# A change to a kernel

A Trainium2 kernel in Tile for eight cores. Each change is traced through the code before it is run; then its result is given, and at the end why.

## The inputs

From the reference program:

~~~python
kernel_name = 'mk_seq_postln_d1_jaxref_r8_bfee4a'
_drawn_inputs = setup_float32
def setup_float32(seed: int=0):
    np.random.seed(seed)
    _w = jnp.asarray
    def _L0_attn_setup():
        import jax, jax.numpy as jnp
        import numpy as np
        B, L, D, H = (2, 256, 128, 16)
        C = D // H
        SCALE = 1.0 / np.sqrt(D).astype(np.float32)
        key = jax.random.key(0)
        ks = jax.random.split(key, 5)
        return {'x': jax.random.normal(ks[0], (B, L, D), dtype=jnp.float32), 'w_qkv': jax.random.normal(ks[1], (3 * D, D), dtype=jnp.float32) * (1.0 / np.sqrt(D)), 'b_qkv': jax.random.normal(ks[2], (3 * D,), dtype=jnp.float32) * 0.02, 'w_o': jax.random.normal(ks[3], (D, D), dtype=jnp.float32) * (1.0 / np.sqrt(D)), 'b_o': jax.random.normal(ks[4], (D,), dtype=jnp.float32) * 0.02}
    _L0_attn_in = _L0_attn_setup()
    def _L0_ffn_setup():
        import jax, jax.numpy as jnp
        import numpy as np
        NUM_EXPERTS = 8
        N_EMBD = 128
        D_FF = 4 * N_EMBD
        B, S = (4, 256)
        key = jax.random.key(0)
        ks = jax.random.split(key, 6)
        x = jax.random.normal(ks[0], (B, S, N_EMBD), dtype=jnp.float32)
        gate_w = jax.random.normal(ks[1], (N_EMBD, NUM_EXPERTS), dtype=jnp.float32) * 0.02
        w1 = jax.random.normal(ks[2], (NUM_EXPERTS, N_EMBD, D_FF), dtype=jnp.float32) * 0.02
        b1 = jnp.zeros((NUM_EXPERTS, D_FF), dtype=jnp.float32)
        w2 = jax.random.normal(ks[3], (NUM_EXPERTS, D_FF, N_EMBD), dtype=jnp.float32) * 0.02
        b2 = jnp.zeros((NUM_EXPERTS, N_EMBD), dtype=jnp.float32)
        return {'x': x, 'gate_w': gate_w, 'w1': w1, 'b1': b1, 'w2': w2, 'b2': b2}
    _L0_ffn_in = _L0_ffn_setup()
    _d = {'L0_attn_x': _L0_attn_in['x'], 'L0_attn_w_qkv': _L0_attn_in['w_qkv'], 'L0_attn_b_qkv': _L0_attn_in['b_qkv'], 'L0_attn_w_o': _L0_attn_in['w_o'], 'L0_attn_b_o': _L0_attn_in['b_o'], 'L0_ffn_gate_w': _L0_ffn_in['gate_w'], 'L0_ffn_w1': _L0_ffn_in['w1'], 'L0_ffn_b1': _L0_ffn_in['b1'], 'L0_ffn_w2': _L0_ffn_in['w2'], 'L0_ffn_b2': _L0_ffn_in['b2']}
    _x0 = _d['L0_attn_x']
    _d['L0_attn_x'] = jax.random.normal(jax.random.fold_in(jax.random.key(0), 1), (8, 512, 128), dtype=_x0.dtype)
    del _x0
    return _d
def setup_float32(seed=0):
    import zlib
    import numpy as np
    out = dict(_drawn_inputs(seed))
    spreads = {'L0_ffn_b1': (0.0, 0.8), 'L0_ffn_b2': (0.0, 0.477)}
    factors = {'L0_attn_b_qkv': 4.89,
     'L0_attn_b_o': 5.421,
     'L0_ffn_gate_w': 3.068,
     'L0_ffn_w1': 6.179,
     'L0_ffn_w2': 5.617}
    for name, (base, spread) in spreads.items():
        noise = np.random.default_rng([zlib.crc32(name.encode()), seed]).standard_normal(out[name].shape)
        drawn = base * np.exp(spread * noise) if base else spread * noise
        out[name] = jnp.asarray(drawn.astype(out[name].dtype))
    for name, factor in factors.items():
        out[name] = (out[name] * factor).astype(out[name].dtype)
    return out
def setup_inputs():
    return {k: jnp.asarray(v).astype(jnp.bfloat16) for k, v in setup_float32(0).items()}
~~~

## The kernel

This version passes the check below.

~~~python
import numpy as np
import concourse.bass as bass
import concourse.tile as tile
from concourse import mybir
from concourse.libnrt import get_dma_mask_from_physical, PhysicalAddress, ArmIdentity
BF = mybir.dt.bfloat16
F16 = mybir.dt.float16
F32 = mybir.dt.float32
I32 = mybir.dt.int32
U32 = mybir.dt.uint32
AF = mybir.ActivationFunctionType
OP = mybir.AluOpType
AX = mybir.AxisListType
ET = mybir.EngineType
SCALE = float(1.0 / np.sqrt(128.0))
EPS = 1e-5
CAP = 96
NS = 3
CAPB = 64
SAFE = 36.0
def input_shard_spec():
    return {"L0_attn_x": (("core_a", "core_b", "hbm"), None, None)}
def phys_of(arm, logical):
    for k in range(128):
        a = ArmIdentity(arm.node_id_4 * 128 + k, n=512 if arm.node_id_4 else 128)
        if a.logical == logical:
            return k
    raise AssertionError
def kernel(tc, ins, outs):
    nc = tc.nc
    out = outs[0]
    x = ins["L0_attn_x"]
    wqkv, bqkv = ins["L0_attn_w_qkv"], ins["L0_attn_b_qkv"]
    wo, bo = ins["L0_attn_w_o"], ins["L0_attn_b_o"]
    gw, w1, b1, w2, b2 = (ins["L0_ffn_" + k] for k in ("gate_w", "w1", "b1", "w2", "b2"))
    ar = np.arange(128)
    cf = np.zeros((128, 3 * 128 + 4 + 8 + 8 + 8 + 4), np.float32)
    cf[:, 0:128] = np.eye(128)
    cf[:, 128:256] = ar[:, None] < ar[None, :]
    cf[:, 256:384] = (ar[:, None] // 8) == (ar[None, :] // 8)
    for i in range(4):
        cf[:, 384 + i] = ((ar // 8) % 4 == i)
    for e in range(8):
        cf[:, 388 + e] = ar + CAP * e
        cf[0, 396 + e] = CAP * e
        cf[0, 404 + e] = CAPB * e
    for b in range(4):
        cf[:, 412 + b] = ar + 128 * b
    cf_d = nc.inline_tensor(cf, name="constf")
    from contextlib import ExitStack
    with ExitStack() as st:
        P1 = st.enter_context(tc.tile_pool(name="p1", bufs=1))
        PW = st.enter_context(tc.tile_pool(name="pw", bufs=3))
        PP = st.enter_context(tc.tile_pool(name="pp", bufs=8))
        psS = st.enter_context(tc.tile_pool(name="psS", bufs=2, space=bass.MemoryType.PSUM))
        psN = st.enter_context(tc.tile_pool(name="psN", bufs=2, space=bass.MemoryType.PSUM))
        psM = st.enter_context(tc.tile_pool(name="psM", bufs=2, space=bass.MemoryType.PSUM))
        nc.scalar.preload_act_table_set("natural_log_exp_and_others")
        def T(shape, dt, name):
            return P1.tile(shape, dt, name=name)
        x_sb = T([128, 4, 128], BF, "x_sb")
        nc.sync.dma_start(out=x_sb[:], in_=x[0].rearrange("(p t) d -> p t d", p=128))
        wq_sb = T([128, 3, 128], BF, "wq_sb")
        nc.scalar.dma_start(out=wq_sb[:], in_=wqkv[:, :].rearrange("(t p) d -> p t d", p=128))
        bq_sb = T([128, 3], BF, "bq_sb")
        nc.sync.dma_start(out=bq_sb[:], in_=bqkv[:].rearrange("(t p) -> p t", p=128))
        cst = T([128, 416], F32, "cst")
        nc.sync.dma_start(out=cst[:], in_=cf_d[:, :])
        wo_sb = T([128, 128], BF, "wo_sb")
        nc.sync.dma_start(out=wo_sb[:], in_=wo[:, :])
        gw_sb = T([128, 8], BF, "gw_sb")
        nc.sync.dma_start(out=gw_sb[:], in_=gw[:, :])
        w1_sb = T([128, 8, 512], BF, "w1_sb")
        w10 = T([128, 8, 512], BF, "w10")
        nc.sync.dma_start(out=w1_sb[:], in_=w1[:, :, :].rearrange("e p f -> p e f"))
        nc.sync.dma_start(out=w10[:], in_=w1[:, 0:1, :].rearrange("e o f -> o e f").broadcast_to([128, 8, 512]))
        bo_sb = T([128, 1], BF, "bo_sb")
        nc.sync.dma_start(out=bo_sb[:], in_=bo[:].rearrange("(e o) -> e o", o=1))
        w1p = T([128, 8, 512], BF, "w1p")
        w2_sb = T([128, 8, 4, 128], BF, "w2_sb")
        b2_sb = T([8, 128], BF, "b2_sb")
        b2r = T([1, 8, 128], BF, "b2r")
        iof = T([128, 128], F32, "iof")
        idb = T([128, 128], BF, "idb")
        z32 = T([128, 512], BF, "z32")
        onz = T([128, 4, 32], BF, "onz")
        vz = T([128, 4, 4, 128], BF, "vz")
        mhalf = T([128, 2], F32, "mhalf")
        ebase = T([128, 8], F32, "ebase")
        onesb = T([128, 128], BF, "onesb")
        ones16 = T([128, 128], F16, "ones16")
        onr = T([128, 128], BF, "onr")
        iota8 = T([128, 8], U32, "iota8")
        iosl = T([128, 8 * CAP], F16, "iosl")
        sid = T([128, 8, 128], F16, "sid")
        sidB = T([128, 4, 128], F16, "sidB")
        posB = T([128, 128], F16, "posB")
        land = T([128, 8, 4, 128], BF, "land")
        bqf = T([128, 3], F32, "bqf")
        def transp(dst, srcs, copy, pool=None, tag="m"):
            ps = (pool or psM).tile([128, 512], BF, name="ps_t", tag=tag)
            for n, s in enumerate(srcs):
                nc.tensor.transpose(ps[:, n * 128:(n + 1) * 128], s, idb[:])
            copy(dst, ps[:, 0:128 * len(srcs)])
        x1b = T([128, 5, 128], BF, "x1b")
        xT = T([128, 512], BF, "xT")
        wT = T([128, 384], BF, "wT")
        qT = T([128, 512], BF, "qT")
        kT = T([128, 512], BF, "kT")
        kTm = T([128, 4, 512], BF, "kTm")
        def proj(k):
            ps = psM.tile([128, 512], F32, name="ps_q", tag="m")
            nc.tensor.matmul(ps[:], lhsT=wT[:, k * 128:(k + 1) * 128], rhs=xT[:], start=True, stop=True)
            return ps
        with tc.manual_schedule(engines={ET.Activation, ET.PE, ET.DVE, ET.Pool}):
            nc.gpsimd.iota(iof[:], pattern=[[1, 128]], base=0, channel_multiplier=-1, allow_small_or_imprecise_dtypes=True)
            nc.vector.memset(z32[:], 0.0)
            nc.vector.tensor_scalar(idb[:], iof[:], 0.0, None, op0=OP.is_equal)
            warm = psS.tile([128, 2, 512], F32, name="S")
            for k in range(8):
                nc.tensor.matmul(warm[:, k % 2, :], lhsT=z32[:, 0:128], rhs=z32[:], start=True, stop=True)
            nc.gpsimd.memset(vz[:].rearrange("p a b c -> p (a b c)").bitcast(U32), 0)
            nc.gpsimd.tensor_copy(bqf[:], bq_sb[:])
            nc.vector.memset(onz[:], 0.0)
            for i in range(4):
                nc.vector.memset(onz[:, i, 8 * i:8 * i + 8], 1.0)
            nc.vector.memset(mhalf[:], -0.5)
            nc.vector.memset(ebase[:], float(np.e))
            nc.vector.memset(onesb[:], 1.0)
            nc.vector.memset(ones16[:], 1.0)
            nc.vector.memset(x1b[:, :, 0:1], 1.0)
            nc.vector.memset(onr[:], 0.0)
            nc.vector.memset(onr[0:1, :], 1.0)
            nc.vector.memset(onr[32:33, :], 1.0)
            transp(xT[:], [x_sb[:, t, :] for t in range(4)], nc.vector.tensor_copy, psN, "nd")
            transp(wT[:, 128:256], [wq_sb[:, 1, :]], nc.scalar.copy)
            transp(wT[:, 0:128], [wq_sb[:, 0, :]], nc.scalar.copy, psN, "nd")
            psk = proj(1)
            psq = proj(0)
            nc.vector.tensor_scalar(kTm[:, 0, :], psk[:], bqf[:, 1:2], cst[:, 384:385], op0=OP.add, op1=OP.mult)
            nc.scalar.activation(qT[:], psq[:], AF.Identity, bias=bqf[:, 0:1])
            nc.scalar.activation(kT[:], psk[:], AF.Identity, bias=bqf[:, 1:2])
            transp(wT[:, 256:384], [wq_sb[:, 2, :]], nc.vector.tensor_copy)
        nc.sync.dma_start(out=w2_sb[:], in_=w2[:, :, :].rearrange("e (c p) d -> p e c d", p=128))
        nc.sync.dma_start(out=b2_sb[:], in_=b2[:, :])
        nc.sync.dma_start(out=b2r[:], in_=b2[:, :].rearrange("(o e) d -> o e d", o=1))
        def keep_warm(nd, n, first=False):
            for k in range(n):
                nc.tensor.matmul(nd[:, 256:512], lhsT=z32[:, 0:128], rhs=z32[:, 0:256], start=first, stop=first,
                                 skip_group_check=True)
        def v_proj():
            psv = psM.tile([128, 512], F32, name="ps_v", tag="m")
            for mc in range(4):
                sl = slice(mc * 128, (mc + 1) * 128)
                nc.tensor.matmul(psv[:, sl], lhsT=xT[:, sl], rhs=wT[:, 256:384], start=True, stop=True)
            for i in range(4):
                src = psv[:].rearrange("p (m j c) -> p m j c", m=4, j=4)[:, :, :, 8 * i:8 * i + 8]
                dst = vz[:, i].rearrange("p m (j c) -> p m j c", j=4)[:, :, :, 8 * i:8 * i + 8]
                nc.vector.tensor_copy(dst, src)
                if i < 3:
                    nc.vector.tensor_scalar(kTm[:, i + 1, :], kT[:], cst[:, 385 + i:386 + i], None, op0=OP.mult)
        WG = T([128, 136], BF, "WG")
        WGl = T([128, 8], BF, "WGl")
        XG = T([128, 136], BF, "XG")
        brow = T([128, 136], BF, "brow")
        csn = T([128, 8], F32, "csn")
        trib = T([128, 128], BF, "trib")
        blkb = T([128, 128], BF, "blkb")
        id16 = T([128, 128], F16, "id16")
        baser = T([128, 2, 8], BF, "baser")
        flag = T([128, 1], I32, "flag")
        fb = T([128, 1], F32, "fb")
        sq = T([128, 2, 512], BF, "sq")
        mm = T([128, 2], F32, "mm")
        bd = T([128, 1], F32, "bd")
        def pool_w1(es):
            for e in es:
                nc.gpsimd.tensor_tensor(w1p[:, e, :], w1_sb[:, e, :], w10[:, e, :], op=OP.subtract)
        def pool_a():
            nc.gpsimd.memset(brow[:], 0.0)
            nc.gpsimd.tensor_scalar(XG[:, 0:128], cst[:, 0:128], 2.0, None, op0=OP.mult)
            nc.gpsimd.tensor_scalar(XG[:, 128:136], gw_sb[:], 2.0, None, op0=OP.mult)
            nc.gpsimd.iota(iota8[:], pattern=[[1, 8]], base=0, channel_multiplier=0, allow_small_or_imprecise_dtypes=True)
            nc.gpsimd.iota(iosl[:], pattern=[[1, 8 * CAP]], base=0, channel_multiplier=0, allow_small_or_imprecise_dtypes=True)
            nc.gpsimd.iota(sid[:], pattern=[[CAP, 8], [0, 128]], base=0, channel_multiplier=1, allow_small_or_imprecise_dtypes=True)
            nc.gpsimd.iota(sidB[:], pattern=[[128, 4], [0, 128]], base=0, channel_multiplier=1, allow_small_or_imprecise_dtypes=True)
            nc.gpsimd.tensor_copy(trib[:], cst[:, 128:256])
            nc.gpsimd.tensor_copy(baser[:].rearrange("p a b -> p (a b)"), cst[:, 396:412])
            nc.gpsimd.tensor_copy(id16[:], cst[:, 0:128])
            nc.gpsimd.tensor_copy(blkb[:], cst[:, 256:384])
            nc.gpsimd.tensor_tensor(sq[:, 0, :], qT[:], qT[:], op=OP.mult)
            nc.gpsimd.tensor_tensor(sq[:, 1, :], kT[:], kT[:], op=OP.mult)
            pool_w1(range(6))
        def pool_b():
            pool_w1(range(6, 8))
            nc.sync.dma_start(out=w1p[0:1], in_=b1[:, :].rearrange("(o e) f -> o e f", o=1))
        def pool_c():
            nc.gpsimd.memset(land[:].rearrange("p a b c -> p (a b c)").bitcast(U32), 0)
        def derived_a():
            transp(WG[:, 0:128], [wo_sb[:]], nc.vector.tensor_copy)
            psg = psM.tile([128, 16], F32, name="ps_wg", tag="m")
            nc.tensor.matmul(psg[:, 0:8], lhsT=wo_sb[:], rhs=gw_sb[:], start=True, stop=True)
            nc.tensor.matmul(psg[:, 8:16], lhsT=onesb[:], rhs=gw_sb[:], start=True, stop=True)
            nc.vector.tensor_copy(WG[:, 128:136], psg[:, 0:8])
            nc.vector.tensor_tensor(WGl[:], psg[:, 0:8], WG[:, 128:136], op=OP.subtract)
            nc.vector.tensor_scalar(csn[:], psg[:, 8:16], -1.0, None, op0=OP.mult)
        def derived_b():
            psb = psM.tile([1, 136], F32, name="ps_br", tag="m")
            kw = dict(skip_group_check=True)
            nc.tensor.matmul(psb[:, 0:128], lhsT=bo_sb[:], rhs=idb[:], start=True, stop=False, **kw)
            nc.tensor.matmul(psb[:, 128:136], lhsT=bo_sb[:], rhs=gw_sb[:], start=False, stop=False, **kw)
            nc.tensor.matmul(psb[:, 128:136], lhsT=bq_sb[:, 2:3], rhs=WGl[:], start=False, stop=False, **kw)
            nc.tensor.matmul(psb[:], lhsT=bq_sb[:, 2:3], rhs=WG[:], start=False, stop=True, **kw)
            nc.vector.tensor_copy(brow[0:1, :], psb[:])
            nc.vector.tensor_tensor(brow[32:33, :], psb[:], brow[0:1, :], op=OP.subtract)
        def guard(n):
            ps = psM.tile([128, 512], F32, name="ps_bd", tag="m")
            nc.tensor.matmul(ps[:], lhsT=blkb[:], rhs=sq[:, n, :], start=True, stop=True)
            nc.vector.tensor_reduce(mm[:, n:n + 1], ps[:], axis=AX.X, op=OP.max)
            if n == 1:
                nc.vector.tensor_tensor(bd[:], mm[:, 0:1], mm[:, 1:2], op=OP.mult)
        def guard_diag():
            db = T([128, 128], BF, "db")
            nc.vector.tensor_scalar(db[:], idb[:], bd[:], None, op0=OP.mult)
            return db
        def guard_flag(db):
            ps2 = psM.tile([128, 128], F32, name="ps_bd2", tag="m")
            nc.tensor.matmul(ps2[:], lhsT=onesb[:], rhs=db[:], start=True, stop=True)
            bm = T([128, 1], F32, "bm")
            nc.vector.tensor_reduce(bm[:], ps2[:], axis=AX.X, op=OP.max)
            nc.vector.tensor_scalar(fb[:], bm[:], (SAFE / SCALE) ** 2, None, op0=OP.is_gt)
        headsT = T([128, 512], BF, "headsT")
        x1 = T([128, 5, 128], F32, "x1")
        pw_ = T([128, 5], F32, "pw_")
        oh = T([128, 5, 8], BF, "oh")
        yo = T([128, 4, 128], BF, "yo")
        perm = T([128, NS, 8 * CAP], BF, "perm")
        posT = T([128, NS * 128], F16, "posT")
        permB = T([128, 512], BF, "permB")
        permTB = T([128, 4, 128], BF, "permTB")
        xsB = T([128, 512], BF, "xsB")
        ysB = T([128, 4, 128], BF, "ysB")
        def qk(u):
            c, i, jp = u // 8, (u // 2) % 4, u % 2
            S = psS.tile([128, 2, 512], F32, name="S")
            for mc in range(4):
                for hh in range(2):
                    r = slice(32 * (2 * jp + hh), 32 * (2 * jp + hh) + 32)
                    nc.tensor.matmul(S[:, hh, mc * 128:(mc + 1) * 128], lhsT=kTm[r, i, mc * 128:(mc + 1) * 128],
                                     rhs=qT[r, c * 128:(c + 1) * 128], start=True, stop=True,
                                     tile_position=(32 * (2 * jp + hh), 0))
            pt = PP.tile([128, 2, 512], BF, name="pt")
            nc.scalar.activation(pt[:], S[:], AF.Exp, scale=SCALE)
            return pt
        def av(nd, i, pts):
            kw = dict(skip_group_check=True)
            for mc in range(4):
                for dn in range(2):
                    for j in range(4):
                        r = slice(32 * j, 32 * j + 32)
                        nc.tensor.matmul(nd[r, dn * 128:(dn + 1) * 128],
                                         lhsT=onz[:, i, :] if dn else vz[:, i, mc, r],
                                         rhs=pts[j // 2][:, j % 2, mc * 128:(mc + 1) * 128],
                                         start=(i == 0 and mc == 0 and dn == 0), stop=(i == 3 and mc == 3),
                                         tile_position=(0, 32 * j), **kw)
        def norm_rc(nd):
            rc = PW.tile([128, 128], F32, name="rc")
            nc.vector.reciprocal(rc[:], nd[:, 128:256])
            return rc
        def norm_mul(t, nd, rc):
            nc.vector.tensor_tensor(headsT[:, t * 128:(t + 1) * 128], nd[:, 0:128], rc[:], op=OP.mult)
        def z_mm(t, xt=None, ht=None, pool=None, tag="m"):
            sl = slice(t * 128, (t + 1) * 128)
            xt = xT[:, sl] if xt is None else xt
            ht = headsT[:, sl] if ht is None else ht
            pz = (pool or psM).tile([128, 136], F32, name="ps_z", tag=tag)
            kw = dict(skip_group_check=True)
            nc.tensor.matmul(pz[:], lhsT=xt, rhs=XG[:], start=True, stop=False, **kw)
            nc.tensor.matmul(pz[:], lhsT=onr[:], rhs=brow[:], start=False, stop=False, **kw)
            nc.tensor.matmul(pz[:, 128:136], lhsT=ht, rhs=WGl[:], start=False, stop=False, **kw)
            nc.tensor.matmul(pz[:], lhsT=ht, rhs=WG[:], start=False, stop=True, **kw)
            return pz
        def ln_stats(src, mv=None, rs=None):
            bs = PW.tile([128, 6], F32, name="bs")
            nc.vector.bn_stats(bs[:], src)
            mv = PW.tile([128, 2], F32, name="mv") if mv is None else mv
            nc.vector.bn_aggr(mv[:], bs[:])
            ve = PW.tile([128, 1], F32, name="ve")
            nc.vector.tensor_scalar(ve[:], mv[:, 1:2], EPS, None, op0=OP.add)
            rs = PW.tile([128, 1], F32, name="rs") if rs is None else rs
            nc.gpsimd.tensor_tensor(rs[:], ve[:], mhalf[:, 0:1], op=OP.pow)
            return mv, rs
        def onehot(t, pz, mv):
            L = PW.tile([128, 8], F32, name="L")
            nc.vector.scalar_tensor_tensor(L[:], csn[:], mv[:, 0:1], pz[:, 128:136], op0=OP.mult, op1=OP.add)
            mx = PW.tile([128, 8], F32, name="mx")
            nc.vector.max(mx[:], L[:])
            ix = PW.tile([128, 8], U32, name="ix")
            nc.vector.max_index(ix[:], mx[:], L[:])
            nc.vector.tensor_tensor(oh[:, t, :], iota8[:], ix[:, 0:1].broadcast_to([128, 8]), op=OP.is_equal)
            return L, mx
        def x1_out(t, pz, mv, rs, which):
            dst, lo = (x1b, 1) if which == 0 else (x1, 0)
            nc.vector.tensor_scalar(dst[:, t, lo:128], pz[:, lo:128], mv[:, 0:1], rs[:], op0=OP.subtract, op1=OP.mult)
        def prob_pow(L, mx, rs):
            Ls = PW.tile([128, 8], F32, name="Ls")
            nc.vector.tensor_scalar(Ls[:], L[:], mx[:, 0:1], rs[:], op0=OP.subtract, op1=OP.mult)
            ex = PW.tile([128, 8], F32, name="ex")
            nc.gpsimd.tensor_tensor(ex[:], ebase[:], Ls[:], op=OP.pow)
            return ex
        def prob_sum(t, ex):
            sm = PW.tile([128, 1], F32, name="sm")
            nc.vector.reduce_sum(sm[:], ex[:], axis=AX.X)
            nc.vector.reciprocal(pw_[:, t:t + 1], sm[:])
        def post_dve(t, pz):
            mv, rs = ln_stats(pz[:, 0:128])
            L, mx = onehot(t, pz, mv)
            x1_out(t, pz, mv, rs, 0)
            x1_out(t, pz, mv, rs, 1)
            return prob_pow(L, mx, rs)
        def rank_mm(t):
            pk = psM.tile([128, 8], F32, name="ps_k", tag="m")
            nc.tensor.matmul(pk[:], lhsT=onr[:], rhs=baser[:, t // NS, :], start=True, stop=False)
            for tt in range(t % NS):
                nc.tensor.matmul(pk[:], lhsT=onesb[:], rhs=oh[:, tt, :], start=False, stop=False)
            nc.tensor.matmul(pk[:], lhsT=trib[:], rhs=oh[:, t, :], start=False, stop=True)
            return pk
        def rank_dve(t, pk):
            jk = PW.tile([128, 8], F32, name="jk")
            pos = PW.tile([128, 1], F32, name="pos")
            nc.vector.scalar_tensor_tensor(jk[:], pk[:], 1.0, oh[:, t, :], op0=OP.mult, op1=OP.mult, accum_out=pos[:])
            if t < NS:
                nc.vector.tensor_scalar(perm[:, t, :], iosl[:], pos[:], None, op0=OP.is_equal)
            else:
                nc.vector.tensor_scalar(permB[:], iosl[:, 0:512], pos[:], None, op0=OP.is_equal)
            dp = PW.tile([128, 128], F16, name="dp")
            nc.vector.tensor_scalar(dp[:], id16[:], pos[:], None, op0=OP.mult)
            return dp
        def pos_mm(dp):
            pp = psM.tile([128, 128], F32, name="ps_p", tag="m")
            nc.tensor.matmul(pp[:], lhsT=ones16[:], rhs=dp[:], start=True, stop=True)
            return pp
        def pos_bc(t, pp):
            sl = slice(t * 128, (t + 1) * 128)
            nc.vector.tensor_copy(posT[:, sl], pp[:])
        def build_permT(t):
            sl = slice(128 * t, 128 * t + 128)
            pb = posT[0:CAP, sl].rearrange("p (o n) -> p o n", o=1).broadcast_to([CAP, 8, 128])
            nc.vector.tensor_tensor(permT[0:CAP, :, sl], pb, sid[0:CAP], op=OP.is_equal)
        xs = T([128, 8 * CAP], BF, "xs")
        permT = T([128, 8, NS * 128], BF, "permT")
        H = 4 * CAP
        def gather_mm(h):
            ps = psM.tile([128, H], F32, name="ps_g", tag="m")
            for t in range(NS):
                nc.tensor.matmul(ps[:], lhsT=x1b[:, t, :], rhs=perm[:, t, h * H:(h + 1) * H],
                                 start=(t == 0), stop=(t == NS - 1))
            return ps
        def gather_ev(h, ps):
            nc.scalar.copy(xs[:, h * H:(h + 1) * H], ps[:])
        def count_mm(ts):
            ps = psM.tile([128, 8], F32, name="ps_c", tag="m")
            for t in ts:
                nc.tensor.matmul(ps[:], lhsT=onesb[:], rhs=oh[:, t, :], start=(t == ts[0]), stop=(t == ts[-1]))
            return ps
        fb2 = T([128, 1], F32, "fb2")
        def overflow(ps, cap, prev, dst):
            cm = PW.tile([128, 1], F32, name="cm")
            nc.vector.tensor_reduce(cm[:], ps[:], axis=AX.X, op=OP.max)
            nc.vector.tensor_scalar(dst[:], cm[:], float(cap), prev[:], op0=OP.is_gt, op1=OP.max)
        def gather_b():
            ps = psM.tile([128, 512], F32, name="ps_g", tag="m")
            nc.tensor.matmul(ps[:], lhsT=x1b[:, 3, :], rhs=permB[:], start=True, stop=True)
            for k in range(2):
                sl = slice(256 * k, 256 * k + 256)
                nc.vector.tensor_copy(xsB[:, sl], ps[:, sl])
        def permT_b(dp):
            pp = psM.tile([128, 128], F32, name="ps_p", tag="m")
            nc.tensor.matmul(pp[:], lhsT=ones16[:], rhs=dp[:], start=True, stop=True)
            nc.vector.tensor_copy(posB[:], pp[:])
            pb = posB[:].rearrange("p (o n) -> p o n", o=1).broadcast_to([128, 4, 128])
            nc.vector.tensor_tensor(permTB[:], pb, sidB[:], op=OP.is_equal)
        def ffn1_b(k):
            S = psS.tile([128, 2, 512], F32, name="S")
            for e in range(4):
                for c in range(4):
                    o = (e % 2) * 256 + c * 64
                    nc.tensor.matmul(S[:, e // 2, o:o + 64], lhsT=w1p[:, 4 * k + e, c * 128:(c + 1) * 128],
                                     rhs=xsB[:, (4 * k + e) * 64:(4 * k + e) * 64 + 64], start=True, stop=True)
            h = PP.tile([128, 2, 512], BF, name="pt")
            nc.scalar.activation(h[:], S[:], AF.Gelu)
            return h
        def ffn2_b(ps, k, h):
            for q in range(2):
                r = slice(64 * q, 64 * q + 64)
                nc.tensor.matmul(ps[r, :, :], lhsT=onesb[0:1, 0:64], rhs=b2r[0:1, 4 * k + q:4 * k + 4:2, :],
                                 start=True, stop=False, tile_position=(0, 64 * q), skip_group_check=True)
            for e in range(4):
                q = 64 * (e % 2)
                for c in range(4):
                    o = (e % 2) * 256 + c * 64
                    nc.tensor.matmul(ps[q:q + 64, e // 2, :], lhsT=h[:, e // 2, o:o + 64],
                                     rhs=w2_sb[:, 4 * k + e, c, :], start=False, stop=(c == 3),
                                     tile_position=(0, q), skip_group_check=True)
            nc.vector.tensor_copy(ysB[:, 2 * k:2 * k + 2, :], ps[:])
        def combine_b(ps):
            for b in range(4):
                nc.tensor.matmul(ps, lhsT=permTB[:, b, :], rhs=ysB[:, b, :], start=(b == 0), stop=(b == 3))
            nc.vector.scalar_tensor_tensor(acc3[:], ps, pw_[:, 3:4], x1[:, 3, :], op0=OP.mult, op1=OP.add)
        hs = T([128, 8, 4, CAP], BF, "hs")
        def ffn1_sparse(e2):
            S = psS.tile([128, 2, 512], F32, name="S")
            for k in range(2):
                e = 2 * e2 + k
                for c in range(4):
                    nc.tensor.matmul(S[:, k, c * CAP:(c + 1) * CAP], lhsT=w1p[:, e, c * 128:(c + 1) * 128],
                                     rhs=xs[:, e * CAP:(e + 1) * CAP], start=True, stop=True)
            nc.scalar.activation(hs[:, 2 * e2:2 * e2 + 2].rearrange("p a b c -> p a (b c)"), S[:, :, 0:4 * CAP], AF.Gelu)
        ysb = T([128, 8, 128], BF, "ysb")
        def ffn2_sparse_mm(ps, h, ks):
            if ks[0] == 0:
                nc.tensor.matmul(ps[0:CAP].rearrange("p a b -> p (a b)"), lhsT=onesb[0:1, 0:CAP],
                                 rhs=b2r[0:1, 4 * h:4 * h + 4, :].rearrange("p a b -> p (a b)"), start=True, stop=False,
                                 skip_group_check=True)
            for k in ks:
                e = 4 * h + k
                for c in range(4):
                    nc.tensor.matmul(ps[0:CAP, k, :], lhsT=hs[:, e, c, :], rhs=w2_sb[:, e, c, :],
                                     start=False, stop=(c == 3), skip_group_check=True)
        def ffn2_sparse_ev(ps, h, copy):
            copy(ysb[0:CAP, 4 * h:4 * h + 4, :], ps[0:CAP])
        def combine_ps():
            return psS.tile([128, 2, 512], F32, name="S")
        def combine_mm(t, ps):
            for e in range(8):
                nc.tensor.matmul(ps, lhsT=permT[0:CAP, e, t * 128:(t + 1) * 128], rhs=ysb[0:CAP, e, :],
                                 start=(e == 0), stop=(e == 7))
            return ps
        def combine_acc(t, ps):
            a = PW.tile([128, 128], F32, name="acc_s")
            nc.vector.scalar_tensor_tensor(a[:], ps, pw_[:, t:t + 1], x1[:, t, :], op0=OP.mult, op1=OP.add)
            return a
        def ln_group(accs):
            n = len(accs)
            mv = PW.tile([128, n, 2], F32, name="mvg")
            bs = [PW.tile([128, 6], F32, name="bs") for _ in accs]
            for k, a in enumerate(accs):
                nc.vector.bn_stats(bs[k][:], a[:])
            for k in range(n):
                nc.vector.bn_aggr(mv[:, k, :], bs[k][:])
            ve = PW.tile([128, n], F32, name="veg")
            nc.vector.tensor_scalar(ve[:], mv[:, :, 1], EPS, None, op0=OP.add)
            rs = PW.tile([128, n], F32, name="rsg")
            nc.gpsimd.tensor_tensor(rs[:], ve[:], mhalf[:, 0:n], op=OP.pow)
            return [(mv[:, k, :], rs[:, k:k + 1]) for k in range(n)]
        def final_out(dst, a, mv, rs, eng=None):
            (eng or nc.vector).tensor_scalar(dst, a[:], mv[:, 0:1], rs, op0=OP.subtract, op1=OP.mult)
        x1T = T([128, 128], BF, "x1T")
        def x1_transpose(t):
            ps = psM.tile([128, 128], BF, name="ps_xt", tag="m")
            nc.tensor.transpose(ps[:], x1b[:, t, :], idb[:])
            nc.vector.tensor_copy(x1T[:], ps[:])
        def ffn1_dense(e2):
            S = psS.tile([128, 2, 512], F32, name="S")
            for k in range(2):
                e = e2 * 2 + k
                for c in range(4):
                    nc.tensor.matmul(S[:, k, c * 128:(c + 1) * 128], lhsT=w1p[:, e, c * 128:(c + 1) * 128],
                                     rhs=x1T[:], start=True, stop=True)
            h = PP.tile([128, 2, 512], BF, name="pt")
            nc.scalar.activation(h[:], S[:], AF.Gelu)
            return h
        acc3 = T([128, 128], F32, "acc3")
        mv3 = T([128, 2], F32, "mv3")
        rs3 = T([128, 1], F32, "rs3")
        def dense_init(t):
            G = PW.tile([128, 8], F32, name="G")
            nc.vector.tensor_scalar(G[:], oh[:, t, :], pw_[:, t:t + 1], None, op0=OP.mult)
            psg = psM.tile([8, 128], F32, name="ps_gt", tag="m")
            nc.tensor.transpose(psg[:], G[:], cst[:, 0:128])
            GT = PW.tile([8, 128], BF, name="GT")
            nc.vector.tensor_copy(GT[:], psg[:])
            psb = psM.tile([128, 128], F32, name="ps_b", tag="m")
            nc.tensor.matmul(psb[:], lhsT=GT[:], rhs=b2_sb[:], start=True, stop=True)
            acc = acc3
            nc.vector.tensor_tensor(acc[:], psb[:], x1[:, t, :], op=OP.add)
            return G, acc
        def ffn2_dense_mm(e2, h):
            psy = psM.tile([128, 2, 128], F32, name="ps_y", tag="m")
            for k in range(2):
                for c in range(4):
                    nc.tensor.matmul(psy[:, k, :], lhsT=h[:, k, c * 128:(c + 1) * 128], rhs=w2_sb[:, 2 * e2 + k, c, :],
                                     start=(c == 0), stop=(c == 3))
            return psy
        def ffn2_dense_acc(e2, psy, G, acc):
            for k in range(2):
                e = 2 * e2 + k
                nc.vector.scalar_tensor_tensor(acc[:], psy[:, k, :], G[:, e:e + 1], acc[:], op0=OP.mult, op1=OP.add)
        def ffn2_dense(e2, h, G, acc):
            ffn2_dense_acc(e2, ffn2_dense_mm(e2, h), G, acc)
        def exact_tile(t):
            qf = T([128, 128], BF, "qf")
            nc.vector.tensor_copy(qf[:], qT[:, bass.ds(t * 128, 128)])
            xf = T([128, 128], BF, "xf")
            nc.vector.tensor_copy(xf[:], xT[:, bass.ds(t * 128, 128)])
            ph = psM.tile([128, 128], F32, name="ps_h", tag="m")
            for j in range(4):
                for i in range(4):
                    r = slice(32 * j, 32 * j + 32)
                    d0 = 32 * j + 8 * i
                    S = psS.tile([128, 2, 512], F32, name="S")
                    nc.tensor.matmul(S[:, 0, :], lhsT=qf[r, :], rhs=kTm[r, i, :], start=True, stop=True,
                                     tile_position=(32 * j, 0))
                    m = PW.tile([128, 1], F32, name="em")
                    nc.vector.reduce_max(m[:], S[:, 0, :], axis=AX.X)
                    nm = PW.tile([128, 1], F32, name="enm")
                    nc.vector.tensor_scalar(nm[:], m[:], -SCALE, None, op0=OP.mult)
                    pe = PP.tile([128, 2, 512], BF, name="pt")
                    dn = PW.tile([128, 1], F32, name="edn")
                    nc.scalar.activation(pe[:, 0, :], S[:, 0, :], AF.Exp, bias=nm[:], scale=SCALE, accum_out=dn[:])
                    rd = PW.tile([128, 1], F32, name="erd")
                    nc.vector.reciprocal(rd[:], dn[:])
                    nc.vector.tensor_scalar(pe[:, 0, :], pe[:, 0, :], rd[:], None, op0=OP.mult)
                    pst = psM.tile([128, 512], BF, name="ps_et", tag="m")
                    for mc in range(4):
                        nc.tensor.transpose(pst[:, mc * 128:(mc + 1) * 128], pe[:, 0, mc * 128:(mc + 1) * 128], idb[:])
                    nc.vector.tensor_copy(pe[:, 1, :], pst[:])
                    for mc in range(4):
                        nc.tensor.matmul(ph[:, d0:d0 + 8], lhsT=pe[:, 1, mc * 128:(mc + 1) * 128],
                                         rhs=vz[:, i, mc, d0:d0 + 8], start=(mc == 0), stop=(mc == 3))
            hb = PW.tile([128, 128], BF, name="hb")
            nc.vector.tensor_copy(hb[:], ph[:])
            hf = T([128, 128], BF, "hf")
            transp(hf[:], [hb[:]], nc.vector.tensor_copy)
            prob_sum(4, post_dve(4, z_mm(4, xf[:], hf[:])))
            x1_transpose(4)
            G, acc = dense_init(4)
            for e2 in range(4):
                ffn2_dense(e2, ffn1_dense(e2), G, acc)
            yt = T([128, 128], BF, "yt")
            ln_stats(acc[:], mv3, rs3)
            final_out(yt[:], acc, mv3, rs3[:])
            nc.vector.tensor_copy(yo[:, bass.ds(t, 1), :].rearrange("p o d -> p (o d)"), yt[:])
        def exact_all():
            with tc.For_i(0, 4, 1) as t:
                exact_tile(t)
        with tc.manual_schedule(engines={ET.Activation, ET.PE, ET.DVE, ET.Pool}):
            nds, ex, dp = {}, {}, {}
            def new_nd(c):
                nds[c] = psN.tile([128, 512], F32, name="nd", tag="nd")
                return nds[c]
            pts = {0: qk(0), 1: qk(1)}
            pool_a()
            v_proj()
            keep_warm(new_nd(0), 6, True)
            def attn_qk(u):
                if u < 32:
                    pts[u] = qk(u)
            def attn_av(P):
                c, i = P // 4, P % 4
                av(nds[c], i, (pts.pop(2 * P), pts.pop(2 * P + 1)))
            warm_n = {0: 4, 2: 0, 3: 0}
            for P in range(15):
                c, i = P // 4 - 1, P % 4
                attn_qk(2 * P + 2)
                if i == 0 and P > 0:
                    new_nd(P // 4)
                if P == 1:
                    derived_b()
                if P in (2, 3):
                    guard(P - 2)
                if P == 5:
                    guard_flag(db)
                if c >= 0 and i == 2:
                    dp[c] = rank_dve(c, rank_mm(c))
                    prob_sum(c, ex[c])
                if c >= 0 and i == 3:
                    pos_bc(c, pos_mm(dp[c]))
                keep_warm(nds[P // 4], warm_n.get(P, 2), i == 0)
                attn_qk(2 * P + 3)
                attn_av(P)
                if P == 0:
                    derived_a()
                if i == 3:
                    norm_mul(P // 4, nds[P // 4], norm_rc(nds[P // 4]))
                if c >= 0 and i == 0:
                    ex[c] = post_dve(c, z_mm(c))
                    if c == 0:
                        pool_b()
                    if c == 1:
                        pool_c()
                if P in (9, 13):
                    build_permT(c - 1)
                if P == 3:
                    db = guard_diag()
            attn_av(15)
            rc3 = norm_rc(nds[3])
            gather_ev(0, gather_mm(0))
            gather_ev(1, gather_mm(1))
            norm_mul(3, nds[3], rc3)
            pp2 = pos_mm(dp[2])
            cn = count_mm(range(NS))
            pz = z_mm(3, None, None, psN, "nd")
            pos_bc(2, pp2)
            overflow(cn, CAP, fb, fb2)
            ffn1_sparse(0)
            ffn1_sparse(1)
            mv, rs = ln_stats(pz[:, 0:128])
            L, mx = onehot(3, pz, mv)
            x1_out(3, pz, mv, rs, 0)
            ffn1_sparse(2)
            ys0 = psN.tile([128, 4, 128], F32, name="ps_ys", tag="nd")
            ffn2_sparse_mm(ys0, 0, (0, 1))
            dpB = rank_dve(3, rank_mm(3))
            ffn1_sparse(3)
            gather_b()
            ex3 = prob_pow(L, mx, rs)
            x1_out(3, pz, mv, rs, 1)
            ffn2_sparse_mm(ys0, 0, (2, 3))
            hB = [ffn1_b(0)]
            ffn2_sparse_ev(ys0, 0, nc.scalar.copy)
            hB.append(ffn1_b(1))
            permT_b(dpB)
            build_permT(2)
            ys1 = psN.tile([128, 4, 128], F32, name="ps_ys", tag="nd")
            ffn2_sparse_mm(ys1, 1, (0, 1, 2, 3))
            overflow(count_mm([3]), CAPB, fb2, flag)
            ffn2_sparse_ev(ys1, 1, nc.scalar.copy)
            ffn2_b(psM.tile([128, 2, 128], F32, name="ps_y3", tag="m"), 0, hB[0])
            prob_sum(3, ex3)
            ffn2_b(psM.tile([128, 2, 128], F32, name="ps_y3", tag="m"), 1, hB[1])
            cb0 = combine_ps()
            a0 = combine_acc(0, combine_mm(0, cb0[:, 0, 0:128]))
            a1 = combine_acc(1, combine_mm(1, cb0[:, 1, 0:128]))
            f0, f1 = ln_group([a0, a1])
            cb1 = combine_ps()
            combine_mm(2, cb1[:, 1, 0:128])
            combine_b(cb1[:, 0, 0:128])
            a2 = combine_acc(2, cb1[:, 1, 0:128])
            f2 = ln_stats(a2[:])
            final_out(yo[:, 0, :], a0, *f0, nc.gpsimd)
            final_out(yo[:, 1, :], a1, *f1)
            ln_stats(acc3[:], mv3, rs3)
            final_out(yo[:, 2, :], a2, f2[0], f2[1][:])
            rv = nc.values_load(flag[0:1, 0:1], min_val=0, max_val=1, skip_runtime_bounds_check_because="0 or 1 by is_gt")
            with tc.If(rv > 0, preferred_fallthrough_block=False):
                exact_all()
            final_out(yo[:, 3, :], acc3, mv3, rs3[:])
        with tc.collective(replica_groups=[list(range(8))], shared_outs=[land[:]], sems=1) as cc:
            (sem,) = cc.sems
            for arm in tc.SwitchCoreId([ET.Pool], n=128):
                rank = arm.logical % 8
                base = arm.logical - rank
                root = phys_of(arm, base)
                if rank != 0:
                    pa = PhysicalAddress.from_phys(root)
                    cc.remote_dma(land[:, rank], yo[:], remote_sem=sem, pid=pa.pnc, routing_id=pa.rid,
                                  dma_engine_mask=get_dma_mask_from_physical(int(arm) % 128, root))
                else:
                    cc.wait_entry_barrier(synchronizes=[land[:]])
                    inc = 0
                    for r in range(1, 8):
                        inc += bin(get_dma_mask_from_physical(phys_of(arm, base + r), int(arm) % 128)).count("1")
                    cc.wait_inc(sem, inc, acquire=[land[:]])
        ov = out[:, :, :].rearrange("r (p t) d -> p r t d", p=128)
        nc.sync.dma_start(out=ov[:, 0], in_=yo[:])
        nc.scalar.dma_start(out=ov[:, 1:8], in_=land[:, 1:8])
~~~

## The check

Each version is built for the chip and then run in the instruction-level simulator with its race detector on. The run must end, and the outputs must be finite and agree with the reference within bounds. A version can fail by a data race, a semaphore race, a deadlock, NaN or inf, wrong values, a read of memory that it has not written, or a refusal by the build. The simulator fills memory that was never written with NaN and refuses most reads of bytes that still belong to an earlier tile. Tile gives a tile its slot at its first write; tiles of one tag take their slots in the order in which the code first writes them, while other ready work may be reordered; a deadlock over slots is found when the kernel is built.

## Change 1, to the kernel above

~~~diff
--- before.py
+++ after.py
@@ -79,13 +79,14 @@
         w1p = T([128, 8, 512], BF, "w1p")
         w2_sb = T([128, 8, 4, 128], BF, "w2_sb")
         b2_sb = T([8, 128], BF, "b2_sb")
-        b2r = T([1, 8, 128], BF, "b2r")
+        b2bc = T([128, 8, 128], BF, "b2bc")
+        one0 = T([128, 128], BF, "one0")
         iof = T([128, 128], F32, "iof")
         idb = T([128, 128], BF, "idb")
         z32 = T([128, 512], BF, "z32")
         onz = T([128, 4, 32], BF, "onz")
         vz = T([128, 4, 4, 128], BF, "vz")
-        mhalf = T([128, 2], F32, "mhalf")
+        mhalf = T([128, 3], F32, "mhalf")
         ebase = T([128, 8], F32, "ebase")
         onesb = T([128, 128], BF, "onesb")
         ones16 = T([128, 128], F16, "ones16")
@@ -97,6 +98,7 @@
         posB = T([128, 128], F16, "posB")
         land = T([128, 8, 4, 128], BF, "land")
         bqf = T([128, 3], F32, "bqf")
+        bm0 = T([128, 1], F32, "bm0")
         def transp(dst, srcs, copy, pool=None, tag="m"):
             ps = (pool or psM).tile([128, 512], BF, name="ps_t", tag=tag)
             for n, s in enumerate(srcs):
@@ -108,17 +110,15 @@
         qT = T([128, 512], BF, "qT")
         kT = T([128, 512], BF, "kT")
         kTm = T([128, 4, 512], BF, "kTm")
-        def proj(k):
-            ps = psM.tile([128, 512], F32, name="ps_q", tag="m")
-            nc.tensor.matmul(ps[:], lhsT=wT[:, k * 128:(k + 1) * 128], rhs=xT[:], start=True, stop=True)
-            return ps
         with tc.manual_schedule(engines={ET.Activation, ET.PE, ET.DVE, ET.Pool}):
             nc.gpsimd.iota(iof[:], pattern=[[1, 128]], base=0, channel_multiplier=-1, allow_small_or_imprecise_dtypes=True)
             nc.vector.memset(z32[:], 0.0)
             nc.vector.tensor_scalar(idb[:], iof[:], 0.0, None, op0=OP.is_equal)
             warm = psS.tile([128, 2, 512], F32, name="S")
-            for k in range(8):
-                nc.tensor.matmul(warm[:, k % 2, :], lhsT=z32[:, 0:128], rhs=z32[:], start=True, stop=True)
+            def warm_up(n, w):
+                for _ in range(n):
+                    nc.tensor.matmul(warm[:, 0, 0:w], lhsT=z32[:, 0:128], rhs=z32[:, 0:w], start=True, stop=True)
+            warm_up(4, 512)
             nc.gpsimd.memset(vz[:].rearrange("p a b c -> p (a b c)").bitcast(U32), 0)
             nc.gpsimd.tensor_copy(bqf[:], bq_sb[:])
             nc.vector.memset(onz[:], 0.0)
@@ -130,20 +130,31 @@
             nc.vector.memset(ones16[:], 1.0)
             nc.vector.memset(x1b[:, :, 0:1], 1.0)
             nc.vector.memset(onr[:], 0.0)
+            nc.vector.memset(one0[:], 0.0)
+            nc.vector.memset(one0[0:1, :], 1.0)
             nc.vector.memset(onr[0:1, :], 1.0)
             nc.vector.memset(onr[32:33, :], 1.0)
+            nc.gpsimd.tensor_tensor(bm0[:], bqf[:, 1:2], cst[:, 384:385], op=OP.mult)
             transp(xT[:], [x_sb[:, t, :] for t in range(4)], nc.vector.tensor_copy, psN, "nd")
+            warm_up(1, 256)
             transp(wT[:, 128:256], [wq_sb[:, 1, :]], nc.scalar.copy)
             transp(wT[:, 0:128], [wq_sb[:, 0, :]], nc.scalar.copy, psN, "nd")
-            psk = proj(1)
-            psq = proj(0)
-            nc.vector.tensor_scalar(kTm[:, 0, :], psk[:], bqf[:, 1:2], cst[:, 384:385], op0=OP.add, op1=OP.mult)
-            nc.scalar.activation(qT[:], psq[:], AF.Identity, bias=bqf[:, 0:1])
-            nc.scalar.activation(kT[:], psk[:], AF.Identity, bias=bqf[:, 1:2])
-            transp(wT[:, 256:384], [wq_sb[:, 2, :]], nc.vector.tensor_copy)
+            warm_up(2, 256)
+            psk = [psM.tile([128, 256], F32, name="ps_k0", tag="m") for _ in range(2)]
+            for h in range(2):
+                nc.tensor.matmul(psk[h][:], lhsT=wT[:, 128:256], rhs=xT[:, 256 * h:256 * h + 256], start=True, stop=True)
+            psq = psN.tile([128, 512], F32, name="ps_q", tag="nd")
+            nc.tensor.matmul(psq[:], lhsT=wT[:, 0:128], rhs=xT[:], start=True, stop=True)
+            warm_up(4, 256)
+            nc.vector.tensor_scalar(kTm[:, 0, 0:256], psk[0][:], bqf[:, 1:2], cst[:, 384:385], op0=OP.add, op1=OP.mult)
+            nc.scalar.activation(kTm[:, 0, 256:512], psk[1][:], AF.Identity, bias=bm0[:], scale=cst[:, 384:385])
+            nc.scalar.activation(qT[:, 0:128], psq[:, 0:128], AF.Identity, bias=bqf[:, 0:1])
+            for h in range(2):
+                nc.vector.tensor_scalar(kT[:, 256 * h:256 * h + 256], psk[h][:], bqf[:, 1:2], None, op0=OP.add)
+            transp(wT[:, 256:384], [wq_sb[:, 2, :]], nc.vector.tensor_copy, psN, "nd")
         nc.sync.dma_start(out=w2_sb[:], in_=w2[:, :, :].rearrange("e (c p) d -> p e c d", p=128))
         nc.sync.dma_start(out=b2_sb[:], in_=b2[:, :])
-        nc.sync.dma_start(out=b2r[:], in_=b2[:, :].rearrange("(o e) d -> o e d", o=1))
+        nc.sync.dma_start(out=b2bc[:], in_=b2[:, :].rearrange("(o e) d -> o e d", o=1).broadcast_to([128, 8, 128]))
         def keep_warm(nd, n, first=False):
             for k in range(n):
                 nc.tensor.matmul(nd[:, 256:512], lhsT=z32[:, 0:128], rhs=z32[:, 0:256], start=first, stop=first,
@@ -153,12 +164,14 @@
             for mc in range(4):
                 sl = slice(mc * 128, (mc + 1) * 128)
                 nc.tensor.matmul(psv[:, sl], lhsT=xT[:, sl], rhs=wT[:, 256:384], start=True, stop=True)
+            nc.vector.tensor_scalar(kTm[:, 1, :], kT[:], cst[:, 385:386], None, op0=OP.mult)
             for i in range(4):
                 src = psv[:].rearrange("p (m j c) -> p m j c", m=4, j=4)[:, :, :, 8 * i:8 * i + 8]
                 dst = vz[:, i].rearrange("p m (j c) -> p m j c", j=4)[:, :, :, 8 * i:8 * i + 8]
                 nc.vector.tensor_copy(dst, src)
-                if i < 3:
-                    nc.vector.tensor_scalar(kTm[:, i + 1, :], kT[:], cst[:, 385 + i:386 + i], None, op0=OP.mult)
+                if i < 2:
+                    nc.vector.tensor_scalar(kTm[:, i + 2, :], kT[:], cst[:, 386 + i:387 + i], None, op0=OP.mult)
+            nc.vector.tensor_scalar(qT[:, 128:512], psq[:, 128:512], bqf[:, 0:1], None, op0=OP.add)
         WG = T([128, 136], BF, "WG")
         WGl = T([128, 8], BF, "WGl")
         XG = T([128, 136], BF, "XG")
@@ -325,7 +338,9 @@
                 nc.tensor.matmul(pk[:], lhsT=onesb[:], rhs=oh[:, tt, :], start=False, stop=False)
             nc.tensor.matmul(pk[:], lhsT=trib[:], rhs=oh[:, t, :], start=False, stop=True)
             return pk
-        def rank_dve(t, pk):
+        def rank_dve(t, pk, fill=None):
+            if fill:
+                fill()
             jk = PW.tile([128, 8], F32, name="jk")
             pos = PW.tile([128, 1], F32, name="pos")
             nc.vector.scalar_tensor_tensor(jk[:], pk[:], 1.0, oh[:, t, :], op0=OP.mult, op1=OP.mult, accum_out=pos[:])
@@ -393,7 +408,7 @@
         def ffn2_b(ps, k, h):
             for q in range(2):
                 r = slice(64 * q, 64 * q + 64)
-                nc.tensor.matmul(ps[r, :, :], lhsT=onesb[0:1, 0:64], rhs=b2r[0:1, 4 * k + q:4 * k + 4:2, :],
+                nc.tensor.matmul(ps[r, :, :], lhsT=one0[:, 0:64], rhs=b2bc[:, 4 * k + q:4 * k + 4:2, :],
                                  start=True, stop=False, tile_position=(0, 64 * q), skip_group_check=True)
             for e in range(4):
                 q = 64 * (e % 2)
@@ -417,11 +432,11 @@
                                      rhs=xs[:, e * CAP:(e + 1) * CAP], start=True, stop=True)
             nc.scalar.activation(hs[:, 2 * e2:2 * e2 + 2].rearrange("p a b c -> p a (b c)"), S[:, :, 0:4 * CAP], AF.Gelu)
         ysb = T([128, 8, 128], BF, "ysb")
+        def b2_mm(ps, h):
+            nc.tensor.matmul(ps[0:CAP].rearrange("p a b -> p (a b)"), lhsT=one0[:, 0:CAP],
+                             rhs=b2bc[:, 4 * h:4 * h + 4, :].rearrange("p a b -> p (a b)"), start=True, stop=False,
+                             skip_group_check=True)
         def ffn2_sparse_mm(ps, h, ks):
-            if ks[0] == 0:
-                nc.tensor.matmul(ps[0:CAP].rearrange("p a b -> p (a b)"), lhsT=onesb[0:1, 0:CAP],
-                                 rhs=b2r[0:1, 4 * h:4 * h + 4, :].rearrange("p a b -> p (a b)"), start=True, stop=False,
-                                 skip_group_check=True)
             for k in ks:
                 e = 4 * h + k
                 for c in range(4):
@@ -455,6 +470,10 @@
             return [(mv[:, k, :], rs[:, k:k + 1]) for k in range(n)]
         def final_out(dst, a, mv, rs, eng=None):
             (eng or nc.vector).tensor_scalar(dst, a[:], mv[:, 0:1], rs, op0=OP.subtract, op1=OP.mult)
+        def final_act(dst, a, mv, rs):
+            nm = PW.tile([128, 1], F32, name="nm")
+            nc.vector.scalar_tensor_tensor(nm[:], mv[:, 0:1], -1.0, rs, op0=OP.mult, op1=OP.mult)
+            nc.scalar.activation(dst, a[:], AF.Identity, bias=nm[:], scale=rs)
         x1T = T([128, 128], BF, "x1T")
         def x1_transpose(t):
             ps = psM.tile([128, 128], BF, name="ps_xt", tag="m")
@@ -593,54 +612,53 @@
                     build_permT(c - 1)
                 if P == 3:
                     db = guard_diag()
+            nc.scalar.preload_act_table_set("gelu_and_others")
             attn_av(15)
             rc3 = norm_rc(nds[3])
             gather_ev(0, gather_mm(0))
             gather_ev(1, gather_mm(1))
             norm_mul(3, nds[3], rc3)
-            pp2 = pos_mm(dp[2])
-            cn = count_mm(range(NS))
+            pos_bc(2, pos_mm(dp[2]))
             pz = z_mm(3, None, None, psN, "nd")
-            pos_bc(2, pp2)
-            overflow(cn, CAP, fb, fb2)
             ffn1_sparse(0)
             ffn1_sparse(1)
+            ys0 = psN.tile([128, 4, 128], F32, name="ps_ys", tag="nd")
+            b2_mm(ys0, 0)
             mv, rs = ln_stats(pz[:, 0:128])
             L, mx = onehot(3, pz, mv)
             x1_out(3, pz, mv, rs, 0)
             ffn1_sparse(2)
-            ys0 = psN.tile([128, 4, 128], F32, name="ps_ys", tag="nd")
-            ffn2_sparse_mm(ys0, 0, (0, 1))
-            dpB = rank_dve(3, rank_mm(3))
+            dpB = rank_dve(3, rank_mm(3), lambda: x1_out(3, pz, mv, rs, 1))
             ffn1_sparse(3)
             gather_b()
             ex3 = prob_pow(L, mx, rs)
-            x1_out(3, pz, mv, rs, 1)
-            ffn2_sparse_mm(ys0, 0, (2, 3))
-            hB = [ffn1_b(0)]
+            overflow(count_mm(range(NS)), CAP, fb, fb2)
+            ffn2_sparse_mm(ys0, 0, (0, 1, 2, 3))
+            hB = [ffn1_b(0), ffn1_b(1)]
             ffn2_sparse_ev(ys0, 0, nc.scalar.copy)
-            hB.append(ffn1_b(1))
+            ys1 = psN.tile([128, 4, 128], F32, name="ps_ys", tag="nd")
+            b2_mm(ys1, 1)
+            ffn2_sparse_mm(ys1, 1, (0, 1, 2, 3))
+            ffn2_sparse_ev(ys1, 1, nc.scalar.copy)
             permT_b(dpB)
             build_permT(2)
-            ys1 = psN.tile([128, 4, 128], F32, name="ps_ys", tag="nd")
-            ffn2_sparse_mm(ys1, 1, (0, 1, 2, 3))
-            overflow(count_mm([3]), CAPB, fb2, flag)
-            ffn2_sparse_ev(ys1, 1, nc.scalar.copy)
+            cnB = count_mm([3])
             ffn2_b(psM.tile([128, 2, 128], F32, name="ps_y3", tag="m"), 0, hB[0])
+            overflow(cnB, CAPB, fb2, flag)
             prob_sum(3, ex3)
             ffn2_b(psM.tile([128, 2, 128], F32, name="ps_y3", tag="m"), 1, hB[1])
             cb0 = combine_ps()
+            cb1 = combine_ps()
             a0 = combine_acc(0, combine_mm(0, cb0[:, 0, 0:128]))
+            combine_b(cb1[:, 0, 0:128])
             a1 = combine_acc(1, combine_mm(1, cb0[:, 1, 0:128]))
-            f0, f1 = ln_group([a0, a1])
-            cb1 = combine_ps()
-            combine_mm(2, cb1[:, 1, 0:128])
-            combine_b(cb1[:, 0, 0:128])
-            a2 = combine_acc(2, cb1[:, 1, 0:128])
+            f0, f3, f1 = ln_group([a0, acc3, a1])
+            a2 = combine_acc(2, combine_mm(2, cb1[:, 1, 0:128]))
+            final_act(yo[:, 0, :], a0, *f0)
+            final_act(yo[:, 1, :], a1, *f1)
+            nc.vector.tensor_copy(mv3[:], f3[0])
+            nc.vector.tensor_copy(rs3[:], f3[1])
             f2 = ln_stats(a2[:])
-            final_out(yo[:, 0, :], a0, *f0, nc.gpsimd)
-            final_out(yo[:, 1, :], a1, *f1)
-            ln_stats(acc3[:], mv3, rs3)
             final_out(yo[:, 2, :], a2, f2[0], f2[1][:])
             rv = nc.values_load(flag[0:1, 0:1], min_val=0, max_val=1, skip_runtime_bounds_check_because="0 or 1 by is_gt")
             with tc.If(rv > 0, preferred_fallthrough_block=False):
~~~

### Trace

1. Hunks in order.
 - b2r [1,8,128] becomes b2bc [128,8,128]; one0 is new; mhalf widens to [128,3]; bm0 is new.
 - proj is removed. warm_up writes only warm[:, 0, ...].
 - The opening block has one0 memsets, bm0 on Pool, and psk as two [128,256] tiles of tag "m". psq moves to psN tag "nd". kTm[:,0] is split between DVE and ACT. qT is written only in columns 0:128, and kT is written by DVE.
 - The b2 load broadcasts into b2bc.
 - v_proj reorders the kTm copies and, at its end, writes qT[:, 128:512] from psq.
 - rank_dve gains fill. ffn2_b and the new b2_mm use one0 and b2bc over 128 rows.
 - final_act is new on ACT.
 - The tail adds a preload of the gelu set, moves the overflow counts, allocates cb0 and cb1 together, and calls ln_group on three accumulators with copies into mv3 and rs3.

2. b2 rows. one0 is set to 0.0 on all rows and then `one0[0:1, :]` to 1.0, so lhsT=one0 selects row 0 of b2bc. b2bc is loaded on all 128 rows by the broadcast DMA, so the zero rows multiply finite data. The sum is b2 once, as before. For ffn2_b the slice `4 * k + q:4 * k + 4:2` still gives two experts, a [64, 2, 128] output. The start=True in b2_mm covers all of ys0's 512 columns for 96 partitions, and the later matmuls with start=False add to it.

3. Opening block slots. Tag "m": the wk transpose, psk[0], then psk[1], which reuses the first slot after the ACT copy into wT. Tag "nd": the xT transpose, the wq transpose, psq in the first slot, and the wv transpose in the second. new_nd(0) then takes the wv transpose's slot, which is free once DVE has copied it into wT, as v_proj's matmuls need; the last read of psq, which is the last line of v_proj, is written before new_nd(0) in the code. DVE reads psk[0] while ACT reads psk[1]: separate banks. The later DVE read of psk[1] for kT shares a bank with the ACT read, and Tile orders same-bank access by two engines.

4. kTm[:, 0, 256:512] is scale*psk + bm0 with bm0 = bqf*mask, which equals (psk+b)*mask. The Trainium skill (ScalarE: Activation LUTs) gives out = func(scale*in + bias) with per-partition pointers for both, so the operands are legal. bm0 follows the write of bqf on Pool, and each core reads only its own partitions.

5. qT. The block writes `nc.scalar.activation(qT[:, 0:128], psq[:, 0:128], ...)`. Question: who reads columns 128:512, and when? qk(0) and qk(1) have c = 0 and read columns 0:128 only; qk(8) is the first to read 128:256, at P = 3 through `attn_qk(2 * P + 2)`, long after v_proj. For the attention scores the split is sound.

6. The other reader is pool_a: `nc.gpsimd.tensor_tensor(sq[:, 0, :], qT[:], qT[:], op=OP.mult)`, over all 512 columns. No hunk touches it. The second block calls, in order, `pts = {0: qk(0), 1: qk(1)}`, `pool_a()`, `v_proj()`. So this read is traced before v_proj's `nc.vector.tensor_scalar(qT[:, 128:512], psq[:, 128:512], ...)`. At that point the only write of qT is columns 0:128.

7. Can the order be repaired by scheduling? Dependencies are built from the traced order. The pair on columns 128:512 is read first, write second, so the DVE write is made to follow the Pool read. Both engines are also in the manual_schedule set. qT is a P1 tile with one slot and its own name, so no earlier write fills columns 128:512. Hence the Pool instruction certainly reads 384 never-written columns on 128 partitions, on every schedule.

8. Consequence. Those bytes are NaN in the simulator. sq[:, 0, 128:512] takes NaN, guard(0) sends it through blkb into PSUM, and mm, bd and fb follow. The flag could still compare to 0 or 1, but the read itself has already happened. kT has no such gap: both halves are written in the first block before pool_a.

9. Does the reversed pair cause a deadlock? Pool's sq multiply needs qT[0:128] and kT, both from the first block; DVE's late qT write waits for Pool; new_nd(0) on PE takes the wv transpose's slot, which DVE read in the first block. Nothing in pool_a waits for PE work after that. No cycle.

10. Tail. The gelu preload stands after qk(31), the last Exp outside the If. Identity and copy are filler in every table set by the same skill page. ys0 takes nds[3]'s slot after norm_mul(3). ys1 takes pz's slot after the fill reads it, and that read is traced earlier. cnB and two ps_y3 share two "m" slots; the second ps_y3 follows the first one's copy into ysB on DVE, which depends on nothing later.

11. ln_group with three: bs has three slots in PW, and mhalf[:, 0:3] is fully set by its memset. acc3 is written by combine_b before it. f3 is copied to mv3 and rs3 before the If, and exact_tile rewrites them there. cb0 and cb1 hold both psS slots after the hB activations. cb1's two halves lie in different banks. final_act computes (a-mean)*rs as a*rs - mean*rs. These close.

12. Forecast: the certain and earliest fault is pool_a's read of qT[:, 128:512] before its only writer. Its cause is a read of memory never written; NaN on the way to the guard is its consequence and the nearest alternative label. No other fault was found.

Verdict before the run: it reads memory that it has not written, or goes out of bounds (chance of passing: 4 in 100).

### Result

The version read memory that it had not written, or went out of bounds.

~~~text
concourse.bass_interp.WorkerFailure: Worker process crashed during simulation: 1 (exit code 1), 2 (exit code 1), 3 (exit code 1), 4 (exit code 1), 5 (exit code 1), 6 (exit code 1), 7 (exit code 1), 8 (exit code 1)
Worker 1 raised RuntimeError: Attempt to read data for sbuf tensor qT_157 (id: 41) accessed memory that's partially uninitialized
(The other workers' errors are in this exception's `raised`, and on stderr.)
~~~

## Trying a fix

Step 6 of the trace found this fault. The partially uninitialized SBUF tensor `qT_157` is `qT`: `pool_a` squares 512 columns when only 0:128 are written. All eight workers report crashes; the printed error is Worker 1's. Tracing `v_proj()` before `pool_a()` supplies the missing write.

~~~diff
--- before.py
+++ after.py
@@ -570,6 +570,6 @@
                 return nds[c]
             pts = {0: qk(0), 1: qk(1)}
+            v_proj()
             pool_a()
-            v_proj()
             keep_warm(new_nd(0), 6, True)
             def attn_qk(u):
~~~

The late write of `qT[:, 128:512]` now precedes the Pool square, which waits for it. `pool_a` uses only Pool and `v_proj` only PE and DVE, so no engine's own order changes. `v_proj` needs nothing that `pool_a` writes, so no cycle arises; the `vz` memset is earlier. Slots and space stay the same. The main risk is a fault in the rewritten tail, which the early crash may have hidden; its slots and accumulations appear sound. Chance of passing: 88 in 100.

The patched version passed the check.

The pass confirms that writing `qT[:, 128:512]` before the Pool square cures the fault, and that the changed tail gives values within bounds; the patched version was not run on a chip. The patch keeps the whole change. It gives up an overlap: the `sq[:, 0, :]` product, with the Pool work queued behind it, now waits for DVE's late write. Moving only that product behind `v_proj()` would also serve.

## Why change 1 failed

The check refuses this Pool read of bytes never written, and Tile builds its dependencies from the traced order, so it can hold a later-traced write behind a read but cannot supply that read's data. Before the change one activation filled the whole of `qT` in the opening block. A chip could be harmed too (not run): stale SBUF bytes would enter the bound on the attention scores that `guard` computes, so the flag could be wrong either way.

The trace in hindsight. Steps 5 to 7 decided it, and their count holds: 128 columns written, 384 left for a writer traced later. Step 6 is wrong to call `pool_a` the other reader: `exact_tile` reads `qT` too, inside the `If`, but it is traced long after `v_proj()`, so the fault found is the same.

Step 3's order of tag "nd" holds on a recount: xT transpose, wq transpose, psq, wv transpose, nd; the fifth takes the slot of the fourth, whose one reader, the DVE copy into `wT`, comes before v_proj's matmuls, while psq is still held.

Step 8's NaN path into the guard was not reached, since the read itself was refused. Step 9's absence of a cycle agrees with the failing version having been built and simulated up to that read. Steps 10 and 11 found the tail sound, which the pass of the patched version bears out.

To carry over. When a change splits one full-tile write and moves part of it into a later helper, list every reader of any byte of the moved part, on other engines too, and check that each is traced after the write of the bytes it reads. A reader of the unmoved part alone, such as `qk(0)` here, may stay before the helper.
